# Split-precision second top layer, reordered split matmuls and a batch-on-partitions final layer in the DLRM tower tail

A Trainium2 kernel in raw Bass, reviewed for correctness before it was run.

## The reference

~~~python
import numpy as np
import jax
import jax.numpy as jnp
def _softmax(x, axis=-1):
    return jax.nn.softmax(x, axis=axis)
def _gelu(x):
    return jax.nn.gelu(x, approximate=True)
def _silu(x):
    return jax.nn.silu(x)
def _sigmoid(x):
    return jax.nn.sigmoid(x)
def _layernorm(x, axis=-1, eps=1e-05):
    m = jnp.mean(x, axis=axis, keepdims=True)
    v = jnp.var(x, axis=axis, keepdims=True)
    return (x - m) / jnp.sqrt(v + eps)
def _scatter_add(tgt, idx, src, axis=0):
    return tgt.at[idx].add(src)
def _segment_sum(src, seg, n):
    return jax.ops.segment_sum(src, seg, n)
kernel_name = 'mk_dlrm_tower_d1_rec_r8_5889e6'
def setup_inputs(seed: int=0):
    np.random.seed(seed)
    _w = jnp.asarray
    def _rec_inputs():
        import jax
        import jax.numpy as jnp
        _tk = jax.random.key(seed)
        dense_ctx = jax.random.normal(jax.random.fold_in(_tk, 190), (512, 16), jnp.float32)
        ids = jnp.stack([jax.random.randint(jax.random.fold_in(_tk, 200 + f), (512,), 0, v, jnp.int32) for f, v in enumerate([1250, 1250, 12500, 1250, 12500, 1250, 12500, 1250, 1000, 12500, 125000, 1250, 1250, 12500, 12500, 125000, 1250, 1000, 1250, 125000, 1250, 1000, 1250, 12500, 1250, 1250, 1250, 1250, 1250, 1250, 1250, 1250])], axis=1)
        tbl_0 = 0.05 * jax.random.normal(jax.random.fold_in(_tk, 500 + 0), (1250, 64), jnp.float32)
        tbl_1 = 0.05 * jax.random.normal(jax.random.fold_in(_tk, 500 + 1), (1250, 64), jnp.float32)
        tbl_2 = 0.05 * jax.random.normal(jax.random.fold_in(_tk, 500 + 2), (12500, 64), jnp.float32)
        tbl_3 = 0.05 * jax.random.normal(jax.random.fold_in(_tk, 500 + 3), (1250, 64), jnp.float32)
        tbl_4 = 0.05 * jax.random.normal(jax.random.fold_in(_tk, 500 + 4), (12500, 64), jnp.float32)
        tbl_5 = 0.05 * jax.random.normal(jax.random.fold_in(_tk, 500 + 5), (1250, 64), jnp.float32)
        tbl_6 = 0.05 * jax.random.normal(jax.random.fold_in(_tk, 500 + 6), (12500, 64), jnp.float32)
        tbl_7 = 0.05 * jax.random.normal(jax.random.fold_in(_tk, 500 + 7), (1250, 64), jnp.float32)
        tbl_8 = 0.05 * jax.random.normal(jax.random.fold_in(_tk, 500 + 8), (1000, 64), jnp.float32)
        tbl_9 = 0.05 * jax.random.normal(jax.random.fold_in(_tk, 500 + 9), (12500, 64), jnp.float32)
        tbl_10 = 0.05 * jax.random.normal(jax.random.fold_in(_tk, 500 + 10), (125000, 64), jnp.float32)
        tbl_11 = 0.05 * jax.random.normal(jax.random.fold_in(_tk, 500 + 11), (1250, 64), jnp.float32)
        tbl_12 = 0.05 * jax.random.normal(jax.random.fold_in(_tk, 500 + 12), (1250, 64), jnp.float32)
        tbl_13 = 0.05 * jax.random.normal(jax.random.fold_in(_tk, 500 + 13), (12500, 64), jnp.float32)
        tbl_14 = 0.05 * jax.random.normal(jax.random.fold_in(_tk, 500 + 14), (12500, 64), jnp.float32)
        tbl_15 = 0.05 * jax.random.normal(jax.random.fold_in(_tk, 500 + 15), (125000, 64), jnp.float32)
        tbl_16 = 0.05 * jax.random.normal(jax.random.fold_in(_tk, 500 + 16), (1250, 64), jnp.float32)
        tbl_17 = 0.05 * jax.random.normal(jax.random.fold_in(_tk, 500 + 17), (1000, 64), jnp.float32)
        tbl_18 = 0.05 * jax.random.normal(jax.random.fold_in(_tk, 500 + 18), (1250, 64), jnp.float32)
        tbl_19 = 0.05 * jax.random.normal(jax.random.fold_in(_tk, 500 + 19), (125000, 64), jnp.float32)
        tbl_20 = 0.05 * jax.random.normal(jax.random.fold_in(_tk, 500 + 20), (1250, 64), jnp.float32)
        tbl_21 = 0.05 * jax.random.normal(jax.random.fold_in(_tk, 500 + 21), (1000, 64), jnp.float32)
        tbl_22 = 0.05 * jax.random.normal(jax.random.fold_in(_tk, 500 + 22), (1250, 64), jnp.float32)
        tbl_23 = 0.05 * jax.random.normal(jax.random.fold_in(_tk, 500 + 23), (12500, 64), jnp.float32)
        tbl_24 = 0.05 * jax.random.normal(jax.random.fold_in(_tk, 500 + 24), (1250, 64), jnp.float32)
        tbl_25 = 0.05 * jax.random.normal(jax.random.fold_in(_tk, 500 + 25), (1250, 64), jnp.float32)
        tbl_26 = 0.05 * jax.random.normal(jax.random.fold_in(_tk, 500 + 26), (1250, 64), jnp.float32)
        tbl_27 = 0.05 * jax.random.normal(jax.random.fold_in(_tk, 500 + 27), (1250, 64), jnp.float32)
        tbl_28 = 0.05 * jax.random.normal(jax.random.fold_in(_tk, 500 + 28), (1250, 64), jnp.float32)
        tbl_29 = 0.05 * jax.random.normal(jax.random.fold_in(_tk, 500 + 29), (1250, 64), jnp.float32)
        tbl_30 = 0.05 * jax.random.normal(jax.random.fold_in(_tk, 500 + 30), (1250, 64), jnp.float32)
        tbl_31 = 0.05 * jax.random.normal(jax.random.fold_in(_tk, 500 + 31), (1250, 64), jnp.float32)
        _rk = jax.random.fold_in(_tk, 7)
        W_top1 = 0.0606339 * jax.random.normal(jax.random.fold_in(_tk, 801), (272, 512), jnp.float32)
        W_top2 = 0.0441942 * jax.random.normal(jax.random.fold_in(_tk, 802), (512, 256), jnp.float32)
        W_top3 = 0.0625 * jax.random.normal(jax.random.fold_in(_tk, 803), (256, 1), jnp.float32)
        b_top1 = jnp.zeros((512,), jnp.float32)
        b_top2 = jnp.zeros((256,), jnp.float32)
        return (dense_ctx, ids, tbl_0, tbl_1, tbl_2, tbl_3, tbl_4, tbl_5, tbl_6, tbl_7, tbl_8, tbl_9, tbl_10, tbl_11, tbl_12, tbl_13, tbl_14, tbl_15, tbl_16, tbl_17, tbl_18, tbl_19, tbl_20, tbl_21, tbl_22, tbl_23, tbl_24, tbl_25, tbl_26, tbl_27, tbl_28, tbl_29, tbl_30, tbl_31, W_top1, b_top1, W_top2, b_top2, W_top3)
    dense_ctx, ids, tbl_0, tbl_1, tbl_2, tbl_3, tbl_4, tbl_5, tbl_6, tbl_7, tbl_8, tbl_9, tbl_10, tbl_11, tbl_12, tbl_13, tbl_14, tbl_15, tbl_16, tbl_17, tbl_18, tbl_19, tbl_20, tbl_21, tbl_22, tbl_23, tbl_24, tbl_25, tbl_26, tbl_27, tbl_28, tbl_29, tbl_30, tbl_31, W_top1, b_top1, W_top2, b_top2, W_top3 = _rec_inputs()
    def _L0_rec_setup():
        import jax, jax.numpy as jnp
        import numpy as np
        EMB_DIM = 64
        NUM_FIELDS = 32
        NUM_PAIRS = NUM_FIELDS * (NUM_FIELDS - 1) // 2
        D1 = 256
        BATCH = 256
        key = jax.random.key(seed)
        k1, k2, k3 = jax.random.split(key, 3)
        feat_emb = jax.random.normal(k1, (BATCH, NUM_FIELDS, EMB_DIM), dtype=jnp.float32)
        lim_k = float(np.sqrt(6.0 / (EMB_DIM + EMB_DIM)))
        kernel = jax.random.uniform(k2, (EMB_DIM, NUM_PAIRS, EMB_DIM), minval=-lim_k, maxval=lim_k, dtype=jnp.float32)
        lim_w = float(np.sqrt(6.0 / (NUM_PAIRS + D1)))
        W = jax.random.uniform(k3, (D1, NUM_PAIRS), minval=-lim_w, maxval=lim_w, dtype=jnp.float32)
        b = jnp.zeros((D1,), dtype=jnp.float32)
        return {'feat_emb': feat_emb, 'kernel': kernel, 'W': W, 'b': b}
    _L0_rec_all = _L0_rec_setup()
    _L0_rec_in = {k: v for k, v in _L0_rec_all.items() if k in ('kernel', 'W', 'b')}
    del _L0_rec_all
    return {'dense_ctx': dense_ctx, 'ids': ids, 'tbl_0': tbl_0, 'tbl_1': tbl_1, 'tbl_2': tbl_2, 'tbl_3': tbl_3, 'tbl_4': tbl_4, 'tbl_5': tbl_5, 'tbl_6': tbl_6, 'tbl_7': tbl_7, 'tbl_8': tbl_8, 'tbl_9': tbl_9, 'tbl_10': tbl_10, 'tbl_11': tbl_11, 'tbl_12': tbl_12, 'tbl_13': tbl_13, 'tbl_14': tbl_14, 'tbl_15': tbl_15, 'tbl_16': tbl_16, 'tbl_17': tbl_17, 'tbl_18': tbl_18, 'tbl_19': tbl_19, 'tbl_20': tbl_20, 'tbl_21': tbl_21, 'tbl_22': tbl_22, 'tbl_23': tbl_23, 'tbl_24': tbl_24, 'tbl_25': tbl_25, 'tbl_26': tbl_26, 'tbl_27': tbl_27, 'tbl_28': tbl_28, 'tbl_29': tbl_29, 'tbl_30': tbl_30, 'tbl_31': tbl_31, 'W_top1': W_top1, 'b_top1': b_top1, 'W_top2': W_top2, 'b_top2': b_top2, 'W_top3': W_top3, 'L0_rec_kernel': _L0_rec_in['kernel'], 'L0_rec_W': _L0_rec_in['W'], 'L0_rec_b': _L0_rec_in['b']}
def reference(dense_ctx, ids, tbl_0, tbl_1, tbl_2, tbl_3, tbl_4, tbl_5, tbl_6, tbl_7, tbl_8, tbl_9, tbl_10, tbl_11, tbl_12, tbl_13, tbl_14, tbl_15, tbl_16, tbl_17, tbl_18, tbl_19, tbl_20, tbl_21, tbl_22, tbl_23, tbl_24, tbl_25, tbl_26, tbl_27, tbl_28, tbl_29, tbl_30, tbl_31, W_top1, b_top1, W_top2, b_top2, W_top3, L0_rec_kernel, L0_rec_W, L0_rec_b):
    import jax
    import jax.numpy as jnp
    def _L0_rec_ref(feat_emb, kernel, W, b):
        import jax, jax.numpy as jnp
        import numpy as np
        EMB_DIM = 64
        NUM_FIELDS = 32
        NUM_PAIRS = NUM_FIELDS * (NUM_FIELDS - 1) // 2
        D1 = 256
        BATCH = 256
        num_fields = feat_emb.shape[1]
        rows, cols = np.triu_indices(num_fields, k=1)
        p = feat_emb[:, rows, :]
        q = feat_emb[:, cols, :]
        pij = jnp.einsum('bpe,dpe,bpd->bp', p, kernel, q)
        return pij @ W.T + b
    e = jnp.stack([tbl_0[ids[:, 0]], tbl_1[ids[:, 1]], tbl_2[ids[:, 2]], tbl_3[ids[:, 3]], tbl_4[ids[:, 4]], tbl_5[ids[:, 5]], tbl_6[ids[:, 6]], tbl_7[ids[:, 7]], tbl_8[ids[:, 8]], tbl_9[ids[:, 9]], tbl_10[ids[:, 10]], tbl_11[ids[:, 11]], tbl_12[ids[:, 12]], tbl_13[ids[:, 13]], tbl_14[ids[:, 14]], tbl_15[ids[:, 15]], tbl_16[ids[:, 16]], tbl_17[ids[:, 17]], tbl_18[ids[:, 18]], tbl_19[ids[:, 19]], tbl_20[ids[:, 20]], tbl_21[ids[:, 21]], tbl_22[ids[:, 22]], tbl_23[ids[:, 23]], tbl_24[ids[:, 24]], tbl_25[ids[:, 25]], tbl_26[ids[:, 26]], tbl_27[ids[:, 27]], tbl_28[ids[:, 28]], tbl_29[ids[:, 29]], tbl_30[ids[:, 30]], tbl_31[ids[:, 31]]], axis=1)
    z = _L0_rec_ref(e, L0_rec_kernel, L0_rec_W, L0_rec_b)
    z = z.reshape(z.shape[0], -1)
    h = jnp.concatenate([z, dense_ctx], axis=1)
    h = jnp.maximum(h @ W_top1 + b_top1, 0.0)
    h = jnp.maximum(h @ W_top2 + b_top2, 0.0)
    y = h @ W_top3
    return y
_drawn_inputs = setup_inputs
def setup_inputs(seed=0):
    import zlib
    import numpy as np
    out = dict(_drawn_inputs(seed))
    spreads = {'b_top1': (0.0, 0.1), 'b_top2': (0.0, 0.1), 'L0_rec_b': (0.0, 0.1)}
    factors = {'tbl_0': 3.544,
     'tbl_1': 3.084,
     'tbl_2': 3.098,
     'tbl_3': 3.146,
     'tbl_4': 3.324,
     'tbl_5': 3.166,
     'tbl_6': 3.274,
     'tbl_7': 3.158,
     'tbl_8': 3.543,
     'tbl_9': 3.114,
     'tbl_10': 3.307,
     'tbl_11': 3.13,
     'tbl_12': 3.101,
     'tbl_13': 3.432,
     'tbl_14': 3.234,
     'tbl_15': 3.398,
     'tbl_16': 3.589,
     'tbl_17': 3.242,
     'tbl_18': 3.342,
     'tbl_19': 3.062,
     'tbl_20': 3.251,
     'tbl_21': 3.523,
     'tbl_22': 3.643,
     'tbl_23': 2.97,
     'tbl_24': 3.563,
     'tbl_25': 3.021,
     'tbl_26': 3.108,
     'tbl_27': 3.375,
     'tbl_28': 3.229,
     'tbl_29': 3.384,
     'tbl_30': 3.373,
     'tbl_31': 3.405}
    for name, (base, spread) in spreads.items():
        noise = np.random.default_rng([zlib.crc32(name.encode()), seed]).standard_normal(out[name].shape)
        drawn = base * np.exp(spread * noise) if base else spread * noise
        out[name] = jnp.asarray(drawn.astype(out[name].dtype))
    for name, factor in factors.items():
        out[name] = (out[name] * factor).astype(out[name].dtype)
    return out
~~~

## The kernel before

This version passed the check below.

~~~python
from contextlib import ExitStack
import concourse.bass as bass
from concourse import mybir
F32 = mybir.dt.float32
F32R = mybir.dt.float32r
U32 = mybir.dt.uint32
I32 = mybir.dt.int32
ALU = mybir.AluOpType
ACT = mybir.ActivationFunctionType
P = 128
BATCH = 512
FIELDS = 32
EMB = 64
D1 = 256
CTX = 16
H1, H2 = 512, 256
BT = BATCH // P
CHUNKS = FIELDS // 2
CHUNK_ORDER = list(range(CHUNKS))
FIELD = [2 * k + f for k in CHUNK_ORDER for f in range(2)]
ONE_HOT = (0, )
FIELDS_FIRST = [0, 1]
V_ROWS = 125
SPLITS_FIRST = 1
OH_RING = 4
TILES = [(c, i) for c in range(CHUNKS) for i in range(2 * c + 1)]
NT = len(TILES)
GROUPS = NT // 2
COLS = 4
SLOTS = 16
WIN = COLS * SLOTS
WINS = NT // WIN
KS = 8
SLICES = NT // KS
K_RAW = 3
K_RING = 8
POOL_FROM = 12
EARLY = 6
VECTOR_LEAD = 64
POOL_LEAD = 40
T_RING = 3
LEAD = 4
E_RING = 3
G_RING = 4
LATE = SLICES - 8
CTX_ROWS = 96
PROD_RING = 4
def pair_index(i, j):
    return i * FIELDS - i * (i + 1) // 2 + (j - i - 1)
GATHERED = [c for c in range(CHUNKS) if c not in ONE_HOT]
FIELDS_ORDER = FIELDS_FIRST + [c for c in range(CHUNKS) if c not in FIELDS_FIRST]
def last_group(c):
    return ((c + 1) ** 2 - 1) // 2
def plan():
    steps, slices, chunks = [], 0, 0
    for g in range(GROUPS):
        room = (2 * g - KS) // KS + K_RING
        while chunks < CHUNKS and (chunks < len(FIELDS_FIRST) or
                                   chunks * chunks - min(LEAD, max(0, 2 * chunks - 2)) <= 2 * g + 1):
            early = EARLY * (chunks - 1) // 2 if chunks >= len(FIELDS_FIRST) else SPLITS_FIRST if chunks else 0
            while slices < min(POOL_FROM, room, early):
                steps.append(("split", slices))
                slices += 1
            c = FIELDS_ORDER[chunks]
            steps.append(("one_hot" if c in ONE_HOT else "fields", c))
            chunks += 1
        while slices < SLICES and KS * slices <= 2 * g + 1 + KS:
            steps.append(("split", slices))
            slices += 1
        steps.append(("group", g))
        lead = VECTOR_LEAD if slices < POOL_FROM else POOL_LEAD
        if g % 4 == 3 and slices < min(SLICES, room, (2 * g + lead) // KS):
            steps.append(("split", slices))
            slices += 1
    return steps
def build(nc, ids, ids_t, iota, pick, tables, kern, w_pairs, b_int, ctx_rows, w_ctx_rows, w1, b1, w2, b2, w3, ident, selector, out):
    steps = plan()
    with ExitStack() as ctx:
        def sb(name, shape, dt=F32):
            return ctx.enter_context(nc.sbuf_tensor(name, shape, dt))
        def sem(name):
            return ctx.enter_context(nc.semaphore(name))
        ids_sb = sb("ids_sb", [P, BT, FIELDS], U32)
        gathered = sb("gathered", [P, G_RING, BT, 2 * EMB])
        table_raw = sb("table_raw", [V_ROWS, 2, 10 * EMB])
        table_split = sb("table_split", [V_ROWS, 2, 10, 2 * EMB], F32R)
        one_hot = sb("one_hot", [V_ROWS, OH_RING, BATCH], F32R)
        iota_sb = sb("iota_sb", list(iota.shape))
        pick_sb = sb("pick_sb", [P, 3 * EMB], F32R)
        x_split = sb("x_split", [P, FIELDS, BATCH], F32R)
        partner = sb("partner", [P, E_RING, BATCH])
        k_raw = sb("k_raw", [P, K_RAW, KS * P])
        k_hi = sb("k_hi", [P, K_RING, KS, P], F32R)
        k_lo = sb("k_lo", [P, K_RING, KS, P], F32R)
        prod = sb("prod", [P, PROD_RING, 2, BATCH])
        pair_sums = sb("pair_sums", [P, WINS, BATCH])
        ids_raw, ids_f = pair_sums[0:V_ROWS, 0:2].bitcast(I32), pair_sums[0:V_ROWS, 2:4]
        ident_sb = sb("ident_sb", [P, P])
        sel_sb = sb("sel_sb", [P, 2 * 32 - 2])
        w_pairs_raw = k_raw[:, 0, :].rearrange("p (w n) -> p w n", n=D1)
        ctx_split = sb("ctx_split", [CTX_ROWS, BATCH], F32R)
        w_ctx_split = sb("w_ctx_split", [CTX_ROWS, H1], F32R)
        w1_sb = gathered[:, 0:2].rearrange("p r t n -> p (r t n)").rearrange("p (k n) -> p k n", n=H1)
        w2_sb = gathered[:, 2:4].rearrange("p r t n -> p (r t n)").rearrange("p (k n) -> p k n", n=H2)
        w3_sb = sb("w3_sb", [P, H2 // P])
        b_int_sb = sb("b_int_sb", [P, D1 // P])
        b1_sb = sb("b1_sb", [P, H1 // P])
        b2_sb = sb("b2_sb", [P, H2 // P])
        h1_sb = prod[:, 0:2].rearrange("p a b n -> p (a b) n")
        h2_sb, y_sb = prod[:, 2], prod[0:1, 3, 0]
        pick_raw = prod[:, 2, 0, 0:3 * EMB]
        ctx_raw, w_ctx_raw = prod[0:CTX_ROWS, 3, 0], prod[0:CTX_ROWS, 3, 1]
        def late(s, n):
            return [k[:, s % K_RING].rearrange("p k m -> p (k m)").rearrange("p (a n) -> p a n", n=n)
                    for k in (k_hi, k_lo)]
        w1_hi, w1_lo = late(LATE, H1)
        wp_hi, wp_lo = late(LATE + 1, D1)
        sums_hi, sums_lo = zip(*(late(LATE + 2 + k, BATCH) for k in range(2)))
        z_hi, z_lo = late(LATE + 4, BATCH)
        t_ps = ctx.enter_context(nc.psum_tensor("t_ps", [P, T_RING, 2, BATCH], F32))
        tp_ps = ctx.enter_context(nc.psum_tensor("tp_ps", [P, BATCH], F32))
        sum_ps = ctx.enter_context(nc.psum_tensor("sum_ps", [P, BATCH], F32))
        ids_in = sem("ids_in")
        ident_in = sem("ident_in")
        top_in = sem("top_in")
        ctx_in = sem("ctx_in")
        pick_in = sem("pick_in")
        iota_in = sem("iota_in")
        pick_ready = sem("pick_ready")
        ctx_rounded = sem("ctx_rounded")
        ctx_ready = sem("ctx_ready")
        late_rounded = sem("late_rounded")
        late_ready = sem("late_ready")
        last_rounded = sem("last_rounded")
        last_ready = sem("last_ready")
        z_rounded = sem("z_rounded")
        late_in = sem("late_in")
        raw_in = [sem(f"raw_in{r}") for r in range(K_RAW)]
        rows_in = [sem(f"rows_in{r}") for r in range(G_RING)]
        k_rounded = sem("k_rounded")
        k_ready_v = sem("k_ready_v")
        k_ready_p = sem("k_ready_p")
        def wait_split(engine, s):
            if s < POOL_FROM:
                engine.wait_ge(k_ready_v, s + 1)
            else:
                engine.wait_ge(k_ready_p, s - POOL_FROM + 1)
        turned = sem("turned")
        table_in = [sem(f"table_in{k}") for k in range(2)]
        table_rounded = sem("table_rounded")
        table_ready = sem("table_ready")
        one_hot_ready = sem("one_hot_ready")
        one_hot_used = sem("one_hot_used")
        rows_picked = sem("rows_picked")
        x_kept = sem("x_kept")
        small, before = [], 0
        for c in [c for c in FIELDS_ORDER if c in ONE_HOT]:
            for f in range(2):
                per = tables[FIELD[2 * c + f]].shape[0] // V_ROWS
                small.append((FIELD[2 * c + f], per, 0 if per == 10 else 10, before))
                before += per
        def small_of(c, f):
            return 2 * [c for c in FIELDS_ORDER if c in ONE_HOT].index(c) + f
        def load_small(engine, k):
            field, per, _, _ = small[k]
            if k >= 2:
                engine.wait_ge(table_ready, k - 1)
            engine.dma_start(table_raw[:, k % 2, 0:per * EMB],
                             tables[field].rearrange("(p r) e -> p (r e)", r=per)).then_inc(table_in[k % 2], 16)
            engine.dma_start(ids_raw[:, k % 2, :], ids_t[field:field + 1, :].broadcast_to([V_ROWS, BATCH])
                             ).then_inc(table_in[k % 2], 16)
        def wait_bank(engine, c):
            k = FIELDS_ORDER.index(c)
            if k >= 1:
                last = FIELDS_ORDER[k - 1]
                if last in ONE_HOT:
                    engine.wait_ge(partner_ready, k)
                else:
                    engine.wait_ge(high_ready, 2 * GATHERED.index(last) + 2)
        def wait_x(engine, c):
            gathered_by = len([a for a in GATHERED if a <= c])
            picked_by = len([a for a in ONE_HOT if a <= c])
            if gathered_by:
                engine.wait_ge(low_ready, 2 * gathered_by)
            if picked_by:
                engine.wait_ge(x_kept, 2 * picked_by)
        high_ready = sem("high_ready")
        low_ready = sem("low_ready")
        partner_ready = sem("partner_ready")
        t_ready = sem("t_ready")
        prod_ready = sem("prod_ready")
        prod_used = sem("prod_used")
        window_kept = sem("window_kept")
        z_done = sem("z_done")
        z_kept = sem("z_kept")
        h1_done = sem("h1_done")
        h1_kept_a = sem("h1_kept_a")
        h1_kept_v = sem("h1_kept_v")
        h2_done = sem("h2_done")
        h2_kept_a = sem("h2_kept_a")
        h2_kept_v = sem("h2_kept_v")
        y_done = sem("y_done")
        y_kept = sem("y_kept")
        stored = sem("stored")
        block = ctx.enter_context(nc.Block())
        TOP = [
               (w3_sb[:], w3), (b_int_sb[:], b_int), (b1_sb[:], b1), (b2_sb[:], b2)]
        n_top = 16 * len(TOP)
        def late_splits():
            yield w1_hi, w1_lo, w1_sb
            yield wp_hi, wp_lo, w_pairs_raw
            yield sums_hi[0], sums_lo[0], pair_sums[:, 0:2]
            yield sums_hi[1][:, 0:1], sums_lo[1][:, 0:1], pair_sums[:, 2:3]
        @block.sync
        def _(sp):
            sp.dma_start(ids_sb[:], ids.bitcast(U32).rearrange("(t p) f -> p t f", p=P)).then_inc(ids_in, 16)
            def load_slice(s):
                if s >= K_RAW:
                    wait_split(sp, s - K_RAW)
                for half in range(2):
                    sp.dma_start(k_raw[half * EMB:(half + 1) * EMB, s % K_RAW, :],
                                 kern[:, s * KS * P:(s + 1) * KS * P]).then_inc(raw_in[s % K_RAW], 16)
            load_small(sp, 0)
            sp.dma_start(iota_sb[:], iota).then_inc(iota_in, 16)
            load_small(sp, 1)
            sp.dma_start(ident_sb[:], ident).then_inc(ident_in, 16)
            sp.dma_start(sel_sb[:], selector).then_inc(ident_in, 16)
            sp.dma_start(ctx_raw, ctx_rows).then_inc(ctx_in, 16)
            sp.dma_start(w_ctx_raw, w_ctx_rows).then_inc(ctx_in, 16)
            sp.dma_start(pick_raw, pick).then_inc(pick_in, 16)
            for s in range(SLICES):
                load_slice(s)
                if s == K_RING:
                    for dst, src in TOP:
                        sp.dma_start(dst, src).then_inc(top_in, 16)
            wait_split(sp, SLICES - 1)
            sp.dma_start(w_pairs_raw, w_pairs).then_inc(late_in, 16)
            sp.wait_ge(turned, len(GATHERED))
            sp.dma_start(w1_sb, w1[0:D1].rearrange("(k p) n -> p k n", p=P)).then_inc(late_in, 16)
            sp.dma_start(w2_sb, w2.rearrange("(k p) n -> p k n", p=P)).then_inc(late_in, 16)
            sp.wait_ge(y_kept, 1)
            sp.dma_start(out.rearrange("b a -> a b"), y_sb).then_inc(stored, 16)
            sp.wait_ge(stored, 16)
        @block.gpsimd
        def _(pool):
            pool.wait_ge(ids_in, 16)
            def gather(n):
                if n >= G_RING:
                    pool.wait_ge(turned, n - G_RING + 1)
                for f in range(2):
                    field = FIELD[2 * GATHERED[n] + f]
                    for t in range(BT):
                        pool.indirect_dma_start(
                            gathered[:, n % G_RING, t, f * EMB:(f + 1) * EMB], None, tables[field],
                            bass.IndirectOffsetOnAxis(ap=ids_sb[:, t, field:field + 1], axis=0),
                        ).then_inc(rows_in[n % G_RING], 16)
            for n in range(G_RING - 1):
                gather(n)
            for kind, n in steps:
                if kind == "fields" and GATHERED.index(n) + G_RING - 1 < len(GATHERED):
                    gather(GATHERED.index(n) + G_RING - 1)
                if kind == "split" and n >= POOL_FROM:
                    pool.wait_ge(k_rounded, n + 1)
                    hi = k_hi[:, n % K_RING].rearrange("p k m -> p (k m)")
                    lo = k_lo[:, n % K_RING].rearrange("p k m -> p (k m)")
                    pool.tensor_tensor(lo, k_raw[:, n % K_RAW, :], hi.bitcast(F32), ALU.subtract).then_inc(k_ready_p, 1)
            for n, (hi, lo, whole) in enumerate(late_splits()):
                pool.wait_ge(late_rounded, n + 1)
                pool.tensor_tensor(lo, whole, hi.bitcast(F32), ALU.subtract).then_inc(late_ready, 1)
        @block.tensor
        def _(pe):
            def turn(c):
                n = GATHERED.index(c)
                if n == 0:
                    pe.wait_ge(ident_in, 32)
                pe.wait_ge(rows_in[n % G_RING], 2 * BT * 16 * (n // G_RING + 1))
                wait_bank(pe, c)
                for t in range(BT):
                    mm = pe.transpose(tp_ps[:, t * P:(t + 1) * P], gathered[:, n % G_RING, t], ident_sb[:])
                mm.then_inc(turned, 1)
            def pick_rows(c):
                wait_bank(pe, c)
                for f in range(2):
                    k = small_of(c, f)
                    _, per, _, first = small[k]
                    pe.wait_ge(table_ready, k + 1)
                    if f == 1:
                        pe.wait_ge(x_kept, k)
                    for r in range(per):
                        pe.wait_ge(one_hot_ready, first + r + 1)
                        pe.matmul(tp_ps[:], table_split[:, k % 2, r, :], one_hot[:, (first + r) % OH_RING, :],
                                  start=(r == 0), stop=(r == per - 1)).then_inc(one_hot_used, 1)
                pe.wait_ge(x_kept, k + 1)
                if k == 1:
                    pe.wait_ge(pick_ready, 1)
                pe.matmul(tp_ps[:], pick_sb[:, EMB:3 * EMB], x_split[:, 2 * c, :], start=True, stop=False)
                pe.matmul(tp_ps[:], pick_sb[:, 0:2 * EMB], x_split[:, 2 * c + 1, :], start=False,
                          stop=True).then_inc(rows_picked, 1)
            def products(g):
                if g >= T_RING:
                    pe.wait_ge(prod_ready, g - T_RING + 1)
                for h in range(2):
                    t = 2 * g + h
                    c, i = TILES[t]
                    s, k = t // KS, t % KS
                    if t % KS == 0:
                        wait_split(pe, s)
                    if i == 0 or (i == 1 and h == 0):
                        wait_x(pe, c)
                    pe.matmul(t_ps[:, g % T_RING, h, :], k_hi[:, s % K_RING, k, :], x_split[:, i, :], start=True, stop=False)
                    mm = pe.matmul(t_ps[:, g % T_RING, h, :], k_lo[:, s % K_RING, k, :], x_split[:, i, :],
                                   start=False, stop=True)
                mm.then_inc(t_ready, 1)
            def reduce(q):
                w, k = q // SLOTS, q % SLOTS
                pe.wait_ge(prod_ready, 2 * q + 2)
                if k == 0 and w >= 1:
                    pe.wait_ge(window_kept, w)
                for j in range(COLS):
                    t = COLS * q + j
                    mm = pe.matmul(sum_ps[32 * j:32 * j + 32, :], sel_sb[:, 30 - 2 * k:62 - 2 * k],
                                   prod[:, (t // 2) % PROD_RING, t % 2, :], start=(k == 0), stop=(k == SLOTS - 1),
                                   tile_position=(0, 32 * j))
                mm.then_inc(prod_used, 1)
            for kind, n in steps:
                if kind == "fields":
                    turn(n)
                if kind == "one_hot":
                    pick_rows(n)
                if kind == "group":
                    products(n)
                    if n % 2 == 1 and n >= 3:
                        reduce((n - 3) // 2)
            def three(out, w_hi, w_lo, x_hi, x_lo, start, stop):
                pe.matmul(out, w_hi, x_hi, start=start, stop=False)
                pe.matmul(out, w_hi, x_lo, start=False, stop=False)
                return pe.matmul(out, w_lo, x_hi, start=False, stop=stop)
            z_ps = t_ps[:, (GROUPS - 3) % T_RING]
            def z_windows(windows):
                for m in range(D1 // P):
                    for w in windows:
                        cols = slice(m * P, (m + 1) * P)
                        mm = three(z_ps[:, m, :], wp_hi[:, w, cols], wp_lo[:, w, cols], sums_hi[w // 2][:, w % 2, :],
                                   sums_lo[w // 2][:, w % 2, :], start=(w == 0), stop=(w == WINS - 1))
                    if w == WINS - 1:
                        mm.then_inc(z_done, 1)
            pe.wait_ge(late_ready, 4)
            pe.wait_ge(prod_ready, GROUPS - 2)
            z_windows(range(WINS - 1))
            reduce(GROUPS // 2 - 1)
            h1_ps = [t_ps[:, g % T_RING, h, :] for g in (GROUPS - 2, GROUPS - 1) for h in range(2)]
            pe.wait_ge(ctx_ready, 2)
            for n in range(H1 // P):
                pe.matmul(h1_ps[n], w_ctx_split[:, n * P:(n + 1) * P], ctx_split[:], start=True, stop=False)
            pe.wait_ge(last_ready, 1)
            z_windows([WINS - 1])
            for n, m in [(0, 0), (1, 0), (0, 1), (1, 1), (2, 0), (2, 1), (3, 0), (3, 1)]:
                if n == 0:
                    pe.wait_ge(z_kept, m + 1)
                cols = slice(n * P, (n + 1) * P)
                mm = three(h1_ps[n], w1_hi[:, m, cols], w1_lo[:, m, cols], z_hi[:, m, :], z_lo[:, m, :],
                           start=False, stop=(m == 1))
                if m == 1:
                    mm.then_inc(h1_done, 1)
            h2_ps = [tp_ps[:], sum_ps[:]]
            for m in range(H1 // P):
                pe.wait_ge(h1_kept_a if m % 2 == 0 else h1_kept_v, m // 2 + 1)
                for n in range(H2 // P):
                    mm = pe.matmul(h2_ps[n], w2_sb[:, m, n * P:(n + 1) * P], h1_sb[:, m, :],
                                   start=(m == 0), stop=(m == H1 // P - 1))
                    if m == H1 // P - 1:
                        mm.then_inc(h2_done, 1)
            for m in range(H2 // P):
                pe.wait_ge(h2_kept_a if m == 0 else h2_kept_v, 1)
                mm = pe.matmul(z_ps[0:1, 0, :], w3_sb[:, m:m + 1], h2_sb[:, m, :], start=(m == 0),
                               stop=(m == H2 // P - 1))
            mm.then_inc(y_done, 1)
        @block.scalar
        def _(act):
            def keep_window(w):
                act.wait_ge(prod_used, SLOTS * (w + 1))
                act.copy(pair_sums[:, w, :], sum_ps[:]).then_inc(window_kept, 1)
            def round_small(k):
                _, per, _, _ = small[k]
                act.wait_ge(table_in[k % 2], 32 * (k // 2 + 1))
                act.copy(ids_f[:, k % 2, :], ids_raw[:, k % 2, :])
                act.copy(table_split[:, k % 2, 0:per, 0:EMB],
                         table_raw[:, k % 2, 0:per * EMB].rearrange("p (r e) -> p r e", e=EMB)
                         ).then_inc(table_rounded, 1)
            for k in range(min(2, len(small))):
                round_small(k)
            if len(small) > 2:
                load_small(act, 2)
            act.wait_ge(pick_in, 16)
            act.copy(pick_sb[:], pick_raw).then_inc(pick_ready, 1)
            act.wait_ge(ctx_in, 32)
            act.copy(ctx_split[:], ctx_raw).then_inc(ctx_rounded, 1)
            act.copy(w_ctx_split[:], w_ctx_raw).then_inc(ctx_rounded, 1)
            for kind, n in steps:
                if kind == "split":
                    act.wait_ge(raw_in[n % K_RAW], 32 * (n // K_RAW + 1))
                    if n >= K_RING:
                        act.wait_ge(t_ready, (n - K_RING + 1) * KS // 2)
                    act.copy(k_hi[:, n % K_RING].rearrange("p k m -> p (k m)"), k_raw[:, n % K_RAW, :]).then_inc(k_rounded, 1)
                if kind == "one_hot":
                    for f in range(2):
                        k = small_of(n, f)
                        act.wait_ge(one_hot_used, small[k][3] + small[k][1])
                        act.copy(x_split[:, 2 * n + f, :], tp_ps[:]).then_inc(x_kept, 1)
                        if k + 2 < len(small):
                            round_small(k + 2)
                            if k + 3 < len(small) and k + 3 >= 3:
                                load_small(act, k + 3)
                    act.wait_ge(rows_picked, small_of(n, 1) // 2 + 1)
                if kind == "fields":
                    act.wait_ge(turned, GATHERED.index(n) + 1)
                if kind in ("fields", "one_hot"):
                    if n >= E_RING:
                        act.wait_ge(prod_ready, last_group(n - E_RING) + 1)
                    act.copy(partner[:, n % E_RING, :], tp_ps[:]).then_inc(partner_ready, 1)
                if kind == "fields":
                    for f in range(2):
                        rows = slice(f * EMB, (f + 1) * EMB)
                        act.copy(x_split[rows, 2 * n + f, :], tp_ps[rows, :]).then_inc(high_ready, 1)
                if kind == "group" and n % 2 == 1 and n >= 3 and (n - 3) // 2 % SLOTS == SLOTS - 1 and n < GROUPS - 1:
                    keep_window((n - 3) // 2 // SLOTS)
                if kind == "group" and n == LATE * KS // 2 + 20:
                    act.wait_ge(late_in, 48)
                    act.wait_ge(top_in, n_top)
                    act.wait_ge(t_ready, (LATE + 5) * KS // 2)
                    for hi, _, whole in late_splits():
                        act.copy(hi, whole).then_inc(late_rounded, 1)
            act.wait_ge(prod_used, SLOTS * WINS)
            act.copy(sums_hi[1][:, 1, :], sum_ps[:]).then_inc(last_rounded, 1)
            for m in range(2):
                act.wait_ge(z_done, m + 1)
                act.activation(z_hi[:, m, :], t_ps[:, (GROUPS - 3) % T_RING, m, :], ACT.Identity,
                               bias=b_int_sb[:, m:m + 1]).then_inc(z_rounded, 1)
            for m in (0, 2):
                act.wait_ge(h1_done, m + 1)
                act.activation(h1_sb[:, m, :], t_ps[:, (GROUPS - 2 + m // 2) % T_RING, m % 2, :], ACT.Relu,
                               bias=b1_sb[:, m:m + 1]).then_inc(h1_kept_a, 1)
            act.wait_ge(h2_done, 1)
            act.activation(h2_sb[:, 0, :], tp_ps[:], ACT.Relu, bias=b2_sb[:, 0:1]).then_inc(h2_kept_a, 1)
            act.wait_ge(y_done, 1)
            act.copy(y_sb, t_ps[0:1, (GROUPS - 3) % T_RING, 0, :]).then_inc(y_kept, 1)
        @block.vector
        def _(dve):
            dve.wait_ge(iota_in, 16)
            for kind, n in steps:
                if kind == "split" and n < POOL_FROM:
                    dve.wait_ge(k_rounded, n + 1)
                    hi = k_hi[:, n % K_RING].rearrange("p k m -> p (k m)")
                    lo = k_lo[:, n % K_RING].rearrange("p k m -> p (k m)")
                    dve.tensor_tensor(lo, k_raw[:, n % K_RAW, :], hi.bitcast(F32), ALU.subtract).then_inc(k_ready_v, 1)
                if kind == "one_hot":
                    for f in range(2):
                        k = small_of(n, f)
                        _, per, column, first = small[k]
                        dve.wait_ge(table_rounded, k + 1)
                        dve.tensor_tensor(table_split[:, k % 2, 0:per, EMB:],
                                          table_raw[:, k % 2, 0:per * EMB].rearrange("p (r e) -> p r e", e=EMB),
                                          table_split[:, k % 2, 0:per, 0:EMB].bitcast(F32),
                                          ALU.subtract).then_inc(table_ready, 1)
                        for r in range(per):
                            if first + r >= OH_RING:
                                dve.wait_ge(one_hot_used, first + r - OH_RING + 1)
                            dve.tensor_scalar(one_hot[:, (first + r) % OH_RING, :], ids_f[:, k % 2, :],
                                              iota_sb[:, column + r:column + r + 1], None,
                                              ALU.is_equal).then_inc(one_hot_ready, 1)
                if kind == "fields":
                    for f in range(2):
                        dve.wait_ge(high_ready, 2 * GATHERED.index(n) + f + 1)
                        rows, other = slice(f * EMB, (f + 1) * EMB), slice((1 - f) * EMB, (2 - f) * EMB)
                        dve.tensor_tensor(x_split[other, 2 * n + f, :], partner[rows, n % E_RING, :],
                                          x_split[rows, 2 * n + f, :].bitcast(F32), ALU.subtract).then_inc(low_ready, 1)
                if kind == "group":
                    if n == 0:
                        for k, (parts, raw, row) in enumerate([(ctx_split, ctx_raw, 32), (w_ctx_split, w_ctx_raw, 64)]):
                            dve.wait_ge(ctx_rounded, k + 1)
                            low = parts[row:row + CTX, :]
                            dve.tensor_tensor(low, raw[row:row + CTX, :], low.bitcast(F32), ALU.subtract).then_inc(ctx_ready, 1)
                    c0, c1 = TILES[2 * n][0], TILES[2 * n + 1][0]
                    dve.wait_ge(t_ready, n + 1)
                    if n >= PROD_RING:
                        dve.wait_ge(prod_used, (n - PROD_RING) // 2 + 1)
                    dve.wait_ge(partner_ready, FIELDS_ORDER.index(c1) + 1)
                    a, b = c0 % E_RING, c1 % E_RING
                    q = partner[:, a:a + 1, :].broadcast_to([P, 2, BATCH])
                    if b == a + 1:
                        q = partner[:, a:b + 1, :]
                    if b < a:
                        q = partner[:, ::-(E_RING - 1), :]
                    dve.tensor_tensor(prod[:, n % PROD_RING], t_ps[:, n % T_RING], q, ALU.mult).then_inc(prod_ready, 1)
            dve.wait_ge(last_rounded, 1)
            dve.tensor_tensor(sums_lo[1][:, 1, :], sum_ps[:], sums_hi[1][:, 1, :].bitcast(F32),
                              ALU.subtract).then_inc(last_ready, 1)
            dve.wait_ge(top_in, n_top)
            for m in range(2):
                dve.wait_ge(z_rounded, m + 1)
                dve.scalar_tensor_tensor(out=z_lo[:, m, :], in0=t_ps[:, (GROUPS - 3) % T_RING, m, :],
                                         scalar=b_int_sb[:, m:m + 1], in1=z_hi[:, m, :].bitcast(F32), op0=ALU.add,
                                         op1=ALU.subtract).then_inc(z_kept, 1)
            for m in (1, 3):
                dve.wait_ge(h1_done, m + 1)
                dve.tensor_scalar(h1_sb[:, m, :], t_ps[:, (GROUPS - 2 + m // 2) % T_RING, m % 2, :], b1_sb[:, m:m + 1],
                                  0.0, ALU.add, ALU.max).then_inc(h1_kept_v, 1)
            dve.wait_ge(h2_done, 2)
            dve.tensor_scalar(h2_sb[:, 1, :], sum_ps[:], b2_sb[:, 1:2], 0.0, ALU.add, ALU.max).then_inc(h2_kept_v, 1)
def kernel(**inputs):
    import numpy as np
    import concourse.bacc as bacc
    from concourse.bass_utils import run_bass_kernel_spmd
    kern = np.asarray(inputs["L0_rec_kernel"])
    w = np.asarray(inputs["L0_rec_W"])
    kern_tiles = np.zeros((EMB, NT, 2, EMB), kern.dtype)
    w_pairs = np.zeros((P, WINS, D1), w.dtype)
    for t, (c, i) in enumerate(TILES):
        for h in range(2):
            j = 2 * c + h
            if i < j:
                a, b = FIELD[i], FIELD[j]
                pair = pair_index(min(a, b), max(a, b))
                kern_tiles[:, t, h, :] = kern[:, pair, :].T if a < b else kern[:, pair, :]
                q, k = t // COLS, t // COLS % SLOTS
                w_pairs[32 * (t % COLS) + 2 * k + h, q // SLOTS, :] = w[:, pair]
    def three_times(rows):
        out = np.zeros((CTX_ROWS, rows.shape[1]), rows.dtype)
        for k in range(3):
            out[32 * k:32 * k + CTX] = rows
        return out
    selector = np.zeros((P, 62), np.float32)
    selector[0:EMB, 30] = 1
    selector[EMB:P, 31] = 1
    row_numbers = [np.arange(V_ROWS)[:, None] * per + np.arange(per) for per in (10, 8)]
    pick = np.zeros((P, 3 * EMB), np.float32)
    pick[np.arange(P), EMB + np.arange(P) % EMB] = 1
    arrays = {
        "ids_t": np.asarray(inputs["ids"]).T,
        "iota": np.concatenate(row_numbers, axis=1).astype(np.float32),
        "pick": pick,
        "ids": np.asarray(inputs["ids"]),
        **{f"tbl_{f}": np.asarray(inputs[f"tbl_{f}"]) for f in range(FIELDS)},
        "kern": kern_tiles.reshape(EMB, NT * P),
        "w_pairs": w_pairs,
        "b_int": np.asarray(inputs["L0_rec_b"]).reshape(-1, P).T,
        "ctx_rows": three_times(np.asarray(inputs["dense_ctx"]).T),
        "w_ctx_rows": three_times(np.asarray(inputs["W_top1"])[D1:]),
        "w1": np.asarray(inputs["W_top1"]),
        "b1": np.asarray(inputs["b_top1"]).reshape(-1, P).T,
        "w2": np.asarray(inputs["W_top2"]),
        "b2": np.asarray(inputs["b_top2"]).reshape(-1, P).T,
        "w3": np.asarray(inputs["W_top3"]).reshape(-1, P).T,
        "ident": np.eye(P, dtype=np.float32),
        "selector": selector,
    }
    nc = bacc.Bacc("TRN2", target_bir_lowering=False, num_devices=1)
    arrays = {f"in_{name}": np.ascontiguousarray(a) for name, a in arrays.items()}
    aps = {name[3:]: nc.dram_tensor(name, a.shape, mybir.dt.from_np(a.dtype), kind="ExternalInput").ap()
           for name, a in arrays.items()}
    tables = [aps.pop(f"tbl_{f}") for f in range(FIELDS)]
    out = nc.dram_tensor("out_y", (BATCH, 1), F32, kind="ExternalOutput").ap()
    build(nc, tables=tables, out=out, **aps)
    return run_bass_kernel_spmd(nc, [arrays], core_ids=[0]).results[0]["out_y"]
~~~

## The change

The tail of the kernel is shortened by running the second top layer as float32r hi/lo products instead of plain fp32 matmuls. `w2` and `h1` are split into hi and lo parts that reuse K-ring slots 5, 6 and 7 once their last slices are consumed. The high-part matmuls for `z`, `h1` and `h2` are issued as soon as the rounded operand exists, so the tensor engine works while the low part is still being subtracted. The last layer makes `h2` the stationary operand, so `y` lands as a [128, 4] tile and is stored across all partitions.

~~~diff
--- before.py
+++ after.py
@@ -106,9 +106,9 @@
         b_int_sb = sb("b_int_sb", [P, D1 // P])
         b1_sb = sb("b1_sb", [P, H1 // P])
         b2_sb = sb("b2_sb", [P, H2 // P])
         h1_sb = prod[:, 0:2].rearrange("p a b n -> p (a b) n")
-        h2_sb, y_sb = prod[:, 2], prod[0:1, 3, 0]
+        h2_sb, y_sb = prod[:, 2], prod[:, 3, 0, 0:BT]
         pick_raw = prod[:, 2, 0, 0:3 * EMB]
         ctx_raw, w_ctx_raw = prod[0:CTX_ROWS, 3, 0], prod[0:CTX_ROWS, 3, 1]
         def late(s, n):
             return [k[:, s % K_RING].rearrange("p k m -> p (k m)").rearrange("p (a n) -> p a n", n=n)
@@ -116,8 +116,10 @@
         w1_hi, w1_lo = late(LATE, H1)
         wp_hi, wp_lo = late(LATE + 1, D1)
         sums_hi, sums_lo = zip(*(late(LATE + 2 + k, BATCH) for k in range(2)))
         z_hi, z_lo = late(LATE + 4, BATCH)
+        w2_hi, w2_lo = late(LATE + 5, H2)
+        h1_hi, h1_lo = zip(*(late(LATE + 6 + k, BATCH) for k in range(2)))
         t_ps = ctx.enter_context(nc.psum_tensor("t_ps", [P, T_RING, 2, BATCH], F32))
         tp_ps = ctx.enter_context(nc.psum_tensor("tp_ps", [P, BATCH], F32))
         sum_ps = ctx.enter_context(nc.psum_tensor("sum_ps", [P, BATCH], F32))
         ids_in = sem("ids_in")
@@ -195,8 +197,10 @@
         z_kept = sem("z_kept")
         h1_done = sem("h1_done")
         h1_kept_a = sem("h1_kept_a")
         h1_kept_v = sem("h1_kept_v")
+        h1_rounded = sem("h1_rounded")
+        h1_ready = sem("h1_ready")
         h2_done = sem("h2_done")
         h2_kept_a = sem("h2_kept_a")
         h2_kept_v = sem("h2_kept_v")
         y_done = sem("y_done")
@@ -210,8 +214,9 @@
             yield w1_hi, w1_lo, w1_sb
             yield wp_hi, wp_lo, w_pairs_raw
             yield sums_hi[0], sums_lo[0], pair_sums[:, 0:2]
             yield sums_hi[1][:, 0:1], sums_lo[1][:, 0:1], pair_sums[:, 2:3]
+            yield w2_hi, w2_lo, w2_sb
         @block.sync
         def _(sp):
             sp.dma_start(ids_sb[:], ids.bitcast(U32).rearrange("(t p) f -> p t f", p=P)).then_inc(ids_in, 16)
             def load_slice(s):
@@ -238,9 +243,9 @@
             sp.wait_ge(turned, len(GATHERED))
             sp.dma_start(w1_sb, w1[0:D1].rearrange("(k p) n -> p k n", p=P)).then_inc(late_in, 16)
             sp.dma_start(w2_sb, w2.rearrange("(k p) n -> p k n", p=P)).then_inc(late_in, 16)
             sp.wait_ge(y_kept, 1)
-            sp.dma_start(out.rearrange("b a -> a b"), y_sb).then_inc(stored, 16)
+            sp.dma_start(out.rearrange("(p t) a -> p (t a)", t=BT), y_sb).then_inc(stored, 16)
             sp.wait_ge(stored, 16)
         @block.gpsimd
         def _(pool):
             pool.wait_ge(ids_in, 16)
@@ -330,51 +335,72 @@
                 if kind == "group":
                     products(n)
                     if n % 2 == 1 and n >= 3:
                         reduce((n - 3) // 2)
-            def three(out, w_hi, w_lo, x_hi, x_lo, start, stop):
+            def with_high(out, w_hi, w_lo, x_hi, start):
                 pe.matmul(out, w_hi, x_hi, start=start, stop=False)
-                pe.matmul(out, w_hi, x_lo, start=False, stop=False)
-                return pe.matmul(out, w_lo, x_hi, start=False, stop=stop)
+                pe.matmul(out, w_lo, x_hi, start=False, stop=False)
             z_ps = t_ps[:, (GROUPS - 3) % T_RING]
-            def z_windows(windows):
+            def z_high(w):
                 for m in range(D1 // P):
-                    for w in windows:
-                        cols = slice(m * P, (m + 1) * P)
-                        mm = three(z_ps[:, m, :], wp_hi[:, w, cols], wp_lo[:, w, cols], sums_hi[w // 2][:, w % 2, :],
-                                   sums_lo[w // 2][:, w % 2, :], start=(w == 0), stop=(w == WINS - 1))
+                    cols = slice(m * P, (m + 1) * P)
+                    with_high(z_ps[:, m, :], wp_hi[:, w, cols], wp_lo[:, w, cols], sums_hi[w // 2][:, w % 2, :],
+                              start=(w == 0))
+            def z_low(w):
+                for m in range(D1 // P):
+                    mm = pe.matmul(z_ps[:, m, :], wp_hi[:, w, m * P:(m + 1) * P], sums_lo[w // 2][:, w % 2, :],
+                                   start=False, stop=(w == WINS - 1))
                     if w == WINS - 1:
                         mm.then_inc(z_done, 1)
             pe.wait_ge(late_ready, 4)
             pe.wait_ge(prod_ready, GROUPS - 2)
-            z_windows(range(WINS - 1))
+            for w in range(WINS - 1):
+                z_high(w)
+                z_low(w)
             reduce(GROUPS // 2 - 1)
             h1_ps = [t_ps[:, g % T_RING, h, :] for g in (GROUPS - 2, GROUPS - 1) for h in range(2)]
             pe.wait_ge(ctx_ready, 2)
             for n in range(H1 // P):
                 pe.matmul(h1_ps[n], w_ctx_split[:, n * P:(n + 1) * P], ctx_split[:], start=True, stop=False)
+            pe.wait_ge(last_rounded, 1)
+            z_high(WINS - 1)
             pe.wait_ge(last_ready, 1)
-            z_windows([WINS - 1])
-            for n, m in [(0, 0), (1, 0), (0, 1), (1, 1), (2, 0), (2, 1), (3, 0), (3, 1)]:
-                if n == 0:
-                    pe.wait_ge(z_kept, m + 1)
+            z_low(WINS - 1)
+            def h1_high(n, m):
                 cols = slice(n * P, (n + 1) * P)
-                mm = three(h1_ps[n], w1_hi[:, m, cols], w1_lo[:, m, cols], z_hi[:, m, :], z_lo[:, m, :],
-                           start=False, stop=(m == 1))
-                if m == 1:
-                    mm.then_inc(h1_done, 1)
+                with_high(h1_ps[n], w1_hi[:, m, cols], w1_lo[:, m, cols], z_hi[:, m, :], start=False)
+            def h1_low(n, m):
+                return pe.matmul(h1_ps[n], w1_hi[:, m, n * P:(n + 1) * P], z_lo[:, m, :], start=False, stop=(m == 1))
+            pe.wait_ge(z_rounded, 1)
+            for n in range(H1 // P):
+                h1_high(n, 0)
+            pe.wait_ge(z_kept, 1)
+            for n in range(H1 // P):
+                h1_low(n, 0)
+            for n in range(H1 // P):
+                pe.wait_ge(z_rounded, 2)
+                h1_high(n, 1)
+                pe.wait_ge(z_kept, 2)
+                h1_low(n, 1).then_inc(h1_done, 1)
             h2_ps = [tp_ps[:], sum_ps[:]]
+            pe.wait_ge(late_ready, 5)
             for m in range(H1 // P):
-                pe.wait_ge(h1_kept_a if m % 2 == 0 else h1_kept_v, m // 2 + 1)
+                pe.wait_ge(h1_rounded, m + 1)
                 for n in range(H2 // P):
-                    mm = pe.matmul(h2_ps[n], w2_sb[:, m, n * P:(n + 1) * P], h1_sb[:, m, :],
-                                   start=(m == 0), stop=(m == H1 // P - 1))
+                    cols = slice(n * P, (n + 1) * P)
+                    with_high(h2_ps[n], w2_hi[:, m, cols], w2_lo[:, m, cols], h1_hi[m // 2][:, m % 2, :], start=(m == 0))
+                pe.wait_ge(h1_ready, m + 1)
+                for n in range(H2 // P):
+                    mm = pe.matmul(h2_ps[n], w2_hi[:, m, n * P:(n + 1) * P], h1_lo[m // 2][:, m % 2, :],
+                                   start=False, stop=(m == H1 // P - 1))
                     if m == H1 // P - 1:
                         mm.then_inc(h2_done, 1)
-            for m in range(H2 // P):
-                pe.wait_ge(h2_kept_a if m == 0 else h2_kept_v, 1)
-                mm = pe.matmul(z_ps[0:1, 0, :], w3_sb[:, m:m + 1], h2_sb[:, m, :], start=(m == 0),
-                               stop=(m == H2 // P - 1))
+            pe.wait_ge(h2_kept_a, 1)
+            pe.wait_ge(h2_kept_v, 1)
+            for t in range(BT):
+                for m in range(H2 // P):
+                    mm = pe.matmul(z_ps[:, 0, t:t + 1], h2_sb[:, m, t::BT], w3_sb[:, m:m + 1], start=(m == 0),
+                                   stop=(m == H2 // P - 1))
             mm.then_inc(y_done, 1)
         @block.scalar
         def _(act):
             def keep_window(w):
@@ -427,10 +453,13 @@
                 if kind == "group" and n == LATE * KS // 2 + 20:
                     act.wait_ge(late_in, 48)
                     act.wait_ge(top_in, n_top)
                     act.wait_ge(t_ready, (LATE + 5) * KS // 2)
-                    for hi, _, whole in late_splits():
+                    for hi, _, whole in list(late_splits())[:-1]:
                         act.copy(hi, whole).then_inc(late_rounded, 1)
+                if kind == "group" and n == (LATE + 6) * KS // 2 + 1:
+                    act.wait_ge(t_ready, (LATE + 6) * KS // 2)
+                    act.copy(w2_hi, w2_sb).then_inc(late_rounded, 1)
             act.wait_ge(prod_used, SLOTS * WINS)
             act.copy(sums_hi[1][:, 1, :], sum_ps[:]).then_inc(last_rounded, 1)
             for m in range(2):
                 act.wait_ge(z_done, m + 1)
@@ -439,12 +468,15 @@
             for m in (0, 2):
                 act.wait_ge(h1_done, m + 1)
                 act.activation(h1_sb[:, m, :], t_ps[:, (GROUPS - 2 + m // 2) % T_RING, m % 2, :], ACT.Relu,
                                bias=b1_sb[:, m:m + 1]).then_inc(h1_kept_a, 1)
+                act.copy(h1_hi[m // 2][:, 0, :], h1_sb[:, m, :]).then_inc(h1_rounded, 1)
+                act.wait_ge(h1_kept_v, m // 2 + 1)
+                act.copy(h1_hi[m // 2][:, 1, :], h1_sb[:, m + 1, :]).then_inc(h1_rounded, 1)
             act.wait_ge(h2_done, 1)
             act.activation(h2_sb[:, 0, :], tp_ps[:], ACT.Relu, bias=b2_sb[:, 0:1]).then_inc(h2_kept_a, 1)
             act.wait_ge(y_done, 1)
-            act.copy(y_sb, t_ps[0:1, (GROUPS - 3) % T_RING, 0, :]).then_inc(y_kept, 1)
+            act.copy(y_sb, t_ps[:, (GROUPS - 3) % T_RING, 0, 0:BT]).then_inc(y_kept, 1)
         @block.vector
         def _(dve):
             dve.wait_ge(iota_in, 16)
             for kind, n in steps:
@@ -504,8 +536,12 @@
             for m in (1, 3):
                 dve.wait_ge(h1_done, m + 1)
                 dve.tensor_scalar(h1_sb[:, m, :], t_ps[:, (GROUPS - 2 + m // 2) % T_RING, m % 2, :], b1_sb[:, m:m + 1],
                                   0.0, ALU.add, ALU.max).then_inc(h1_kept_v, 1)
+                for k in (m - 1, m):
+                    dve.wait_ge(h1_rounded, k + 1)
+                    dve.tensor_tensor(h1_lo[k // 2][:, k % 2, :], h1_sb[:, k, :], h1_hi[k // 2][:, k % 2, :].bitcast(F32),
+                                      ALU.subtract).then_inc(h1_ready, 1)
             dve.wait_ge(h2_done, 2)
             dve.tensor_scalar(h2_sb[:, 1, :], sum_ps[:], b2_sb[:, 1:2], 0.0, ALU.add, ALU.max).then_inc(h2_kept_v, 1)
 def kernel(**inputs):
     import numpy as np
~~~

## The check

The check is the build for the chip, then a run in the instruction-level simulator with its race detector on. The run must end, and the outputs must be finite and agree with the reference within bounds. The ways it can end:

A. it passes
B. a data race: two accesses to the same memory (SBUF, PSUM or DRAM) that nothing orders, a PSUM bank conflict among them
C. a semaphore race: a wait that different increments can meet, or an increment or clear that is not ordered with a wait and can change what the wait sees
D. deadlock or hang: instructions wait on each other for ever, whether the build finds the cycle, the simulator stops, or the run times out
E. NaN or inf turns up in an output or on the way
F. wrong values: finite, but they differ from the reference by more than the check allows
G. a read of memory that was never written or still holds another tile's data, or an access out of bounds
H. the build refuses the kernel: no space, an operand or instruction that the hardware rules do not allow, or a check of the builder such as low-precision accumulation
I. the chip stops the program with an error

## The review, before the run

**Order on ScalarE around `h1_sb` (least trusted).** For m in (0, 2), ScalarE runs `act.activation(h1_sb[:, m, :], ...).then_inc(h1_kept_a, 1)`. The next instruction is `act.copy(h1_hi[m // 2][:, 0, :], h1_sb[:, m, :])`, which reads the same 512 columns.
- No wait stands between the two. `h1_kept_a` is still incremented, but its only waiter, on the tensor engine, was removed.
- The odd columns are protected: ScalarE waits `h1_kept_v` before reading, and DVE waits `h1_rounded` before subtracting.
- The Trainium skill's "VectorE: DVE Perf Modes" says back-to-back same-engine read-after-write is unsafe without a semaphore, and reports a stale ScalarE accumulator read too.
- The old code has no bare case of this kind. The late split of `pair_sums` reads ScalarE's own writes, but `window_kept` → PE → `t_ready >= 116` orders them. DVE's reuse of `ctx_raw` is closed by `prod_ready` → PE → `t_ready`.
- The earlier pass therefore does not show that the detector accepts this pattern. `act.wait_ge(h1_kept_a, m // 2 + 1)` before the copy would close it.

DVE's read of `h1_sb[:, m - 1]` needs only in-order completion on ScalarE, because the copy's `h1_rounded` follows the activation. The old code relied on the same thing for `ids_f` and `table_rounded`.

**Reused K slots.** LATE is 24, so `w2` takes slot 5 (slice 29, groups 116–119). ScalarE waits `t_ready >= 120` at group 121, which is exact. Pool follows through `late_rounded >= 5`, and PE reads after `late_ready >= 5`. `h1_hi` and `h1_lo` take slots 6 and 7 (slices 30 and 31, groups 120–127). They are written only after `h1_done`, which PE raises after all products. Safe.

**`w2_sb` source.** ScalarE waits `late_in >= 48`, which covers all three late loads, before the first late copy. Pool inherits that order. Shapes are [128, 4, 256] on all three operands.

**Counts.**
- `late_rounded` and `late_ready` reach 4 + 1 = 5.
- `h1_rounded` and `h1_ready` reach 4, against PE waits of 1..4.
- `h1_kept_v` reaches 2, against ScalarE waits of 1 and 2.
- `h1_done` reaches 4, `z_done` 2 and `h2_done` 2.

**Deadlock.** ScalarE at group 121 needs only PE and DVE progress, and every chunk and window step it owes them is already issued. In the h1 exchange, DVE raises `h1_kept_v` before waiting on `h1_rounded`. ScalarE raises `h1_rounded` for the even column before waiting on `h1_kept_v`. No cycle.

**PSUM banks.**
- Each `z_ps[:, m]` and `h1_ps[n]` is its own 2 KiB bank, so interleaving m and n is safe.
- `prod_ready >= 126` frees ring slot 2; `reduce(63)` waits for 128 and frees the other two.
- `sum_ps` is reused for h2 only after `last_ready`.
- ScalarE and DVE read a z bank in turn through `z_rounded`.

**Final layer.** `h2_sb[:, m, t::BT]` gives 128 columns for each t, so `z_ps[p, 0, t]` is y[4p + t]. This matches `out.rearrange("(p t) a -> p (t a)", t=BT)`. Four groups share one bank but run one after another. A later start clears bits and not data (Trainium skill, "PSUM — Partial Sum Buffer"), so earlier columns survive. The old packed transposes into `tp_ps` likewise fill one bank in four pieces. The step-4 stationary fp32 operand and single-column moving operand are new but look legal.

**`prod` reuse.** `h1_sb`, `h2_sb` and `y_sb` overlay ring slots whose last reads are `reduce(62)` and `reduce(63)`, both before `h1_done`.

**Numerics.** hi·hi + lo·hi + hi·lo for h2 is the scheme already used for h1. The final layer stays fp32. No uninitialised read was found.

Chances: A 30%, B 58%, C 2%, D 2%, E 1%, F 2%, G 1%, H 3%, I 1%.
Forecast: B.

## The result

The version failed with a data race.

~~~text
RaceCondition: Single-core race (core 0)
READ(prod) without proper synchronization with prior op WRITE(prod) which is Activation instruction #99, but this READ is only synchronized with Activation instructions through #98.
Prior Instruction I-2083 : ACT Activation wait:S[h1_done]>=1 out=[dt.float32@prod_set:[[4096, 128], [1, 512]]] in=[dt.float32@t_ps_set:[[3072, 128], [1, 512]], dt.float32@b1_sb_set:[[4, 128], [1, 1]], 1, 0] func=ActivationFunctionType.Relu  update:S[h1_kept_a]++1
Current Instruction I-2084 : ACT TensorCopy out=[dt.float32r@k_hi_set+6144:[[8192, 128], [1, 512]]] in=[dt.float32@prod_set:[[4096, 128], [1, 512]]]  update:S[h1_rounded]++1
~~~

## The repair

A later version passed the same check. Against the failing version:

~~~diff
--- before.py
+++ after.py
@@ -467,9 +467,9 @@
                                bias=b_int_sb[:, m:m + 1]).then_inc(z_rounded, 1)
             for m in (0, 2):
                 act.wait_ge(h1_done, m + 1)
-                act.activation(h1_sb[:, m, :], t_ps[:, (GROUPS - 2 + m // 2) % T_RING, m % 2, :], ACT.Relu,
-                               bias=b1_sb[:, m:m + 1]).then_inc(h1_kept_a, 1)
-                act.copy(h1_hi[m // 2][:, 0, :], h1_sb[:, m, :]).then_inc(h1_rounded, 1)
+                for part, kept in [(h1_hi[m // 2][:, 0, :], h1_rounded), (h1_sb[:, m, :], h1_kept_a)]:
+                    act.activation(part, t_ps[:, (GROUPS - 2 + m // 2) % T_RING, m % 2, :], ACT.Relu,
+                                   bias=b1_sb[:, m:m + 1]).then_inc(kept, 1)
                 act.wait_ge(h1_kept_v, m // 2 + 1)
                 act.copy(h1_hi[m // 2][:, 1, :], h1_sb[:, m + 1, :]).then_inc(h1_rounded, 1)
             act.wait_ge(h2_done, 1)
@@ -539,6 +539,8 @@
                                   0.0, ALU.add, ALU.max).then_inc(h1_kept_v, 1)
                 for k in (m - 1, m):
                     dve.wait_ge(h1_rounded, k + 1)
+                    if k % 2 == 0:
+                        dve.wait_ge(h1_kept_a, k // 2 + 1)
                     dve.tensor_tensor(h1_lo[k // 2][:, k % 2, :], h1_sb[:, k, :], h1_hi[k // 2][:, k % 2, :].bitcast(F32),
                                       ALU.subtract).then_inc(h1_ready, 1)
             dve.wait_ge(h2_done, 2)
~~~

## Which parts matter

Each of these was run through the same check:

- only the part of the repair at lines 470 to 472 (from `act.activation(h1_sb[:, m, :], t_ps[:, (GROUPS - 2 + m // 2) % T_RING,`) of the failing version: failed with a data race, as before
- only the part of the repair at lines 542 to 542 (from `dve.tensor_tensor(h1_lo[k // 2][:, k % 2, :], h1_sb[:, k, :], h1_hi[k `) of the failing version: failed with a data race, as before

## Why

**The fault.** In the loop `for m in (0, 2)` on ScalarE, two neighbouring instructions share `h1_sb[:, m, :]`. The first, `act.activation(h1_sb[:, m, :], ...).then_inc(h1_kept_a, 1)`, writes it. The next, `act.copy(h1_hi[m // 2][:, 0, :], h1_sb[:, m, :]).then_inc(h1_rounded, 1)`, reads it. No wait stands between them.

The write raises `h1_kept_a`. The change removed that semaphore's only waiter, the tensor engine's `pe.wait_ge(h1_kept_a if m % 2 == 0 else h1_kept_v, m // 2 + 1)`. In this version nothing waits for the write by its own semaphore.

**The message.** The prior instruction waits `S[h1_done]>=1`, so this is the trip m = 0. The copy's output at `k_hi_set+6144` agrees: one ring slot is 8 × 128 = 1024 elements, 6144 / 1024 = 6, and `h1_hi[0]` is slot (24 + 6) % 8 = 6. `prod` is the tensor under `h1_sb`.

ScalarE is known to be complete only "through #98". By code order, the instruction just before the m = 0 activation (#99) is the second `z_hi` activation. It raises `z_rounded` to 2. The tensor engine waits `pe.wait_ge(z_rounded, 2)` before it raises `h1_done`, and #99 waits on `h1_done`. That chain closes #98 and stops there, so the copy reads what #99 wrote with no proof that #99 has finished. Program order on one engine does not count as that proof.

**The repair.** It has two parts.

- On ScalarE, the copy of the even block is gone. `h1_hi[m // 2][:, 0, :]` is now a second ReLU activation straight from PSUM, so ScalarE no longer reads the even block of `h1_sb`. The rounded part is written first and raises `h1_rounded`. `h1_sb` follows and raises `h1_kept_a`.
- On VectorE, the subtraction reads `h1_sb[:, k, :]`. For even k it now also waits `dve.wait_ge(h1_kept_a, k // 2 + 1)`. The counts fit: ScalarE raises it to 1 and 2, and the waits for k = 0 and k = 2 ask for 1 and 2.

Neither part suffices, as the runs show.

- With only the VectorE part, the bare copy on ScalarE is untouched, so the same pair remains.
- With only the ScalarE part, `h1_rounded` rises before `h1_sb` is written. VectorE's `dve.wait_ge(h1_rounded, k + 1)` then no longer covers the write of `h1_sb[:, k, :]` for even k. That is a new cross-engine race which the reordering creates.

The tool messages of the two partial runs are not printed, so this reading of them comes from the code.

Together the two parts are a cure and do not merely silence the check. One dependency disappears, and the remaining reader waits on the write itself.

A smaller repair would be `act.wait_ge(h1_kept_a, m // 2 + 1)` before the copy, with the failing order kept (not run). In that order the copy's `h1_rounded` follows the activation, and VectorE would need no wait beyond the `h1_rounded` wait it already has. The version before the change relied on the same form when VectorE read `ids_f` after `table_rounded`, and it passed.

**Not involved.** The odd block is copied after `act.wait_ge(h1_kept_v, m // 2 + 1)`, which the repair keeps. The `w2` split, the reordered `z` and `h1` matmuls and the new final layer are unchanged in the passing version.

## On a chip

Not settled: the Trainium skill's "VectorE: DVE Perf Modes" reports stale same-engine read-after-write on trn2, including a ScalarE accumulator output used as the next instruction's `scale`, so in general the missing wait can do harm. Nothing shown measures a 512-column ScalarE copy that trails its writer from the first column; such a read may find every column already written, so on a chip this may show no wrong value.

## The review in hindsight

The forecast was right, and it named the very pair the tool reported. The step that decided it was "No wait stands between the two", with the remark that the only waiter of `h1_kept_a` had been removed.

The review then checked whether the passing version already held such a bare write and read on ScalarE. It closed the one candidate, `pair_sums`, through `window_kept` and `t_ready`. That showed the earlier pass was no evidence that the detector accepts the pattern.

It also kept apart VectorE's read of the even block, which is ordered through the later `h1_rounded`. The partial runs fit that view: once the repair raised `h1_rounded` before the write of `h1_sb`, that read needed its own wait. The wait the review proposed was not run. There is no real flaw to name.

## What to carry to other kernels

When an instruction is added that reads what the instruction just before it on the same engine wrote, look for a wait on the writer's semaphore; program order alone was refused here. A semaphore that is still incremented but has lost its last waiter is a good place to start. When a repair moves an increment ahead of a write, look again at each reader that relied on that increment to cover the write, since here the reordering without the added VectorE wait still failed with a race.
